# A change to a kernel

A Trainium2 kernel in raw Bass. Each change is traced through the code before it is run; then its result is given, and at the end why.

## The inputs

From the reference program:

~~~python
kernel_name = 'mk_macaron_d1_jaxref_r8_032874'
_drawn_inputs = setup_inputs
def setup_inputs(seed: int=0):
    np.random.seed(seed)
    _w = jnp.asarray
    def _L0_attn_setup():
        import jax, jax.numpy as jnp
        import numpy as np
        BATCH, SEQ, D_MODEL, N_HEADS, D_HEAD = (2, 256, 256, 16, 128)
        ATTN_SCALE = np.sqrt(D_HEAD).astype(np.float32)
        IGNORE = jnp.float32(-100000.0)
        key = jax.random.key(seed)
        ks = jax.random.split(key, 5)
        init = 1.0 / np.sqrt(D_MODEL)
        return {'x': jax.random.normal(ks[0], (BATCH, SEQ, D_MODEL), jnp.float32), 'W_Q': jax.random.normal(ks[1], (N_HEADS, D_MODEL, D_HEAD), jnp.float32) * init, 'W_K': jax.random.normal(ks[2], (N_HEADS, D_MODEL, D_HEAD), jnp.float32) * init, 'W_V': jax.random.normal(ks[3], (N_HEADS, D_MODEL, D_HEAD), jnp.float32) * init, 'W_O': jax.random.normal(ks[4], (N_HEADS, D_HEAD, D_MODEL), jnp.float32) * init, 'b_Q': jnp.zeros((N_HEADS, D_HEAD), jnp.float32), 'b_K': jnp.zeros((N_HEADS, D_HEAD), jnp.float32), 'b_V': jnp.zeros((N_HEADS, D_HEAD), jnp.float32), 'b_O': jnp.zeros((D_MODEL,), jnp.float32)}
    _L0_attn_in = _L0_attn_setup()
    def _L0_ffn_setup():
        import jax, jax.numpy as jnp
        import numpy as np
        H = 256
        E = 8
        TOP_K = 2
        I_MOE = 176
        I_SH = 704
        BS, NT = (2, 64)
        key = jax.random.key(seed)
        ks = jax.random.split(key, 7)
        s = lambda d: (1.0 / np.sqrt(d)).astype(np.float32)
        return {'hidden_states': jax.random.normal(ks[0], (BS, NT, H), jnp.float32), 'gate_w': jax.random.normal(ks[1], (E, H), jnp.float32) * s(H), 'w1': jax.random.normal(ks[2], (E, 2 * I_MOE, H), jnp.float32) * s(H), 'w2': jax.random.normal(ks[3], (E, H, I_MOE), jnp.float32) * s(I_MOE), 'shared_gate_up_w': jax.random.normal(ks[4], (2 * I_SH, H), jnp.float32) * s(H), 'shared_down_w': jax.random.normal(ks[5], (H, I_SH), jnp.float32) * s(I_SH), 'shared_gate_w': jax.random.normal(ks[6], (1, H), jnp.float32) * s(H)}
    _L0_ffn_in = _L0_ffn_setup()
    _d = {'L0_attn_x': _L0_attn_in['x'], 'L0_attn_W_Q': _L0_attn_in['W_Q'], 'L0_attn_W_K': _L0_attn_in['W_K'], 'L0_attn_W_V': _L0_attn_in['W_V'], 'L0_attn_W_O': _L0_attn_in['W_O'], 'L0_attn_b_Q': _L0_attn_in['b_Q'], 'L0_attn_b_K': _L0_attn_in['b_K'], 'L0_attn_b_V': _L0_attn_in['b_V'], 'L0_attn_b_O': _L0_attn_in['b_O'], 'L0_ffn_gate_w': _L0_ffn_in['gate_w'], 'L0_ffn_w1': _L0_ffn_in['w1'], 'L0_ffn_w2': _L0_ffn_in['w2'], 'L0_ffn_shared_gate_up_w': _L0_ffn_in['shared_gate_up_w'], 'L0_ffn_shared_down_w': _L0_ffn_in['shared_down_w'], 'L0_ffn_shared_gate_w': _L0_ffn_in['shared_gate_w']}
    _x0 = _d['L0_attn_x']
    _d['L0_attn_x'] = jax.random.normal(jax.random.fold_in(jax.random.key(seed), 1), (4, 256, 256), dtype=_x0.dtype)
    del _x0
    return _d
def setup_inputs(seed=0):
    import zlib
    import numpy as np
    out = dict(_drawn_inputs(seed))
    spreads = {'L0_attn_b_Q': (0.0, 0.1),
     'L0_attn_b_K': (0.0, 0.1),
     'L0_attn_b_V': (0.0, 0.1),
     'L0_attn_b_O': (0.0, 0.1)}
    factors = {}
    for name, (base, spread) in spreads.items():
        noise = np.random.default_rng([zlib.crc32(name.encode()), seed]).standard_normal(out[name].shape)
        drawn = base * np.exp(spread * noise) if base else spread * noise
        out[name] = jnp.asarray(drawn.astype(out[name].dtype))
    for name, factor in factors.items():
        out[name] = (out[name] * factor).astype(out[name].dtype)
    return out
~~~

## The kernel

This version passes the check below. Parts that the changes do not touch are left out, as marked.

~~~python
import numpy as np
import concourse.bass as bass
from concourse import mybir
from contextlib import ExitStack
FP32 = mybir.dt.float32
FP32R = mybir.dt.float32r
BF16 = mybir.dt.bfloat16
I32 = mybir.dt.int32
ALU = mybir.AluOpType
ACT = mybir.ActivationFunctionType
AX = mybir.AxisListType
P = 128
BATCH, SEQ, D = 4, 256, 256
TOK = BATCH * SEQ
NT = TOK // P
KD = D // P
HALF = 512
# ... lines 18 to 28 stand in the diff
NG = NE + 1
NH, DH = 16, 128
NP = NH // 2
NM = TOP_K * NT + NE - 1
# ... lines 33 to 38 stand in the diff
YR = 6
NST = 4
NIN = 8
EPS = 1e-5
IGNORE = -100000.0
BIG = 3.0e38
INV_SCALE = 1.0 / float(np.sqrt(np.float32(DH)))
# ... lines 46 to 56 left out
C_ID = 0
# ... lines 58 to 92 left out
def macaron(nc, x_in, consts, wgate, wgu, wd, w1, w2, wqkv, wo, bqkv, bo, out):
    ctx = ExitStack()
    with ctx:
        def sbuf(name, shape, dt=FP32, stack=ctx):
            return stack.enter_context(nc.sbuf_tensor(name, shape, dt))
        def sem(name):
            return ctx.enter_context(nc.semaphore(name))
# ... lines 100 to 105 left out
        xT_h = sbuf("xT_h", [P, KD, TOK], FP32R)
        xT_l = sbuf("xT_l", [P, KD, TOK], FP32R)
        wg_h = sbuf("wg_h", [P, KD, P], FP32R)
        wg_l = sbuf("wg_l", [P, KD, P], FP32R)
# ... lines 110 to 112 left out
        wgu_h, wd_h, w1_h, area_h = weights("h", FP32R, ctx)
        with ExitStack() as raw_stack:
            wgu_r, wd_r, w1_r, area_r = weights("r", FP32, raw_stack)
        wgu_l, wd_l, w1_l, area_l = weights("l", FP32R, ctx)
        rank_w = sbuf("rank_w", [P, 2, P], BF16)
# ... lines 118 to 121 left out
        bank = [ctx.enter_context(nc.psum_tensor(f"bank{b}", [P, HALF], FP32)) for b in range(8)]
        ident = cst[:, C_ID:C_ID + P]
# ... lines 124 to 141 left out
        s_proj = sem("a_proj")
# ... lines 143 to 145 left out
        def attn_w(t, kind):
            if kind == "w":
                return t[:, 0:QKV].rearrange("p (t k e) -> p t k e", t=3, k=KD)
            if kind == "z":
                return t[:, QKV:QKV + 2 * TOK].rearrange("p (h n) -> p h n", h=2)
            return t[:, QKV + 2 * TOK:QKV + 2 * TOK + 2 * D].rearrange("p (h n) -> p h n", h=2)
        def split_matmuls(pe, psum, lhs, rhs, first, last):
# ... lines 153 to 161 stand in the diff
        def norm_stat(dve, s, j):
            dve.bn_stats(stats[:, j, :], x_res[:, j, :]).then_inc(s["stats"], 1)
        def norm_aggr(dve, s, half):
# ... lines 165 to 171 left out
        def norm_rstd(pool, s, half):
            js = slice(half * HT, (half + 1) * HT)
            pool.wait_ge(s["mv"], (half + 1) * HT)
            pool.tensor_tensor(rstd[:, js], mv[:, js, 1], power[:, 0, :], ALU.add).then_inc(s["rstd"], 1)
            pool.wait_ge(s["rstd"], 2 * half + 1)
            pool.tensor_tensor(rstd[:, js], rstd[:, js], power[:, 1, :], ALU.pow).then_inc(s["rstd"], 1)
        def norm_apply(dve, s, half):
            dve.wait_ge(s["rstd"], 2 * half + 2)
            for j in range(half * HT, (half + 1) * HT):
                dve.tensor_scalar(xn[:, j, :], x_res[:, j, :], mv[:, j, 0:1], rstd[:, j:j + 1],
                                  ALU.subtract, ALU.mult).then_inc(s["xn"], 1)
# ... lines 183 to 190 left out
        def norm_high(act, s, half, banks):
            for k in range(KD):
                act.wait_ge(s["xt"], KD * half + k + 1)
                act.activation(xT_h[:, k, half * HALF:(half + 1) * HALF], bank[banks[k]][:, :],
                               ACT.Copy).then_inc(s["xth"], 1)
        def norm_low(dve, s, half, banks):
            cols = slice(half * HALF, (half + 1) * HALF)
            for k in range(KD):
                dve.wait_ge(s["xth"], KD * half + k + 1)
                dve.tensor_tensor(xT_l[:, k, cols], bank[banks[k]][:, :], xT_h[:, k, cols].bitcast(FP32),
                                  ALU.subtract).then_inc(s["xtl"], 1)
        def norm_wait(pe, s, half):
            pe.wait_ge(s["xth"], KD * (half + 1))
            pe.wait_ge(s["xtl"], KD * (half + 1))
        norm1, norm2, norm3 = norm_sems("norm1"), norm_sems("norm2"), norm_sems("norm3")
        def ffn(tag, first, n, after):
            y_in, in_uses = list(y_before), list(in_before)
            loc = ExitStack()
# ... lines 209 to 217 stand in the diff
                hs = [sb(f"hs{b}", [P, HALF]) for b in range(2)]
                hT_h = sb("hT_h", [P, SC, HALF], FP32R)
                hT_l = sb("hT_l", [P, SC, HALF], FP32R)
                rows = sb("rows", [P, 4, D])
# ... lines 222 to 224 left out
                assert len(ye) == YR
                xeT_h = [sb(f"xeT_h{b}", [P, KD * P], FP32R) for b in range(2)]
                xeT_l = [sb(f"xeT_l{b}", [P, KD * P], FP32R) for b in range(2)]
                row_hot = rows[:, :, :].rearrange("p a b -> p (a b)").bitcast(BF16).rearrange("p (a b) -> p a b", b=P)
                assert row_hot.shape[1] == TOK // P * TOP_K
                token_hot = sb("token_hot", [P, TOP_K * NT, 2, NM], BF16)
                slot_row = sb("slot_row", [P, TOP_K * NT], I32)
                slot_tile = sb("slot_tile", [P, TOP_K * NT], I32)
# ... lines 233 to 240 stand in the diff
                sel = sb("sel", [P, TOP_K, NT, NE])
                tok_f = sel[:, :, :, :].rearrange("p t a b -> p (t a b)")[:, 0:NM]
                assigned = sb("assigned", [P, NT + 1, NE], BF16)
# ... lines 244 to 247 left out
                assert NT == NE
# ... lines 249 to 252 left out
                slot_f = sb("slot_f", [P, TOP_K * NT])
                slot_i = sb("slot_i", [P, TOP_K * NT], I32)
# ... lines 255 to 294 left out
                s_th = sem(f"s_th_{tag}")
                s_thh = sem(f"s_thh_{tag}")
                s_thl = sem(f"s_thl_{tag}")
                s_ed = sem(f"s_ed_{tag}")
                s_ye = sem(f"s_ye_{tag}")
                s_add = s_adds[tag]
                s_out = None if first else sem("s_out")
# ... lines 302 to 331 left out
                def job_high(act, q):
                    _, raw, high, _ = jobs[q]
                    act.wait_ge(s_in[q % NIN], 16 * (in_uses[q % NIN] + q // NIN + 1))
                    act.activation(flat(high), flat(raw), ACT.Copy).then_inc(s_wh, 1)
                def job_low(eng, q, done):
                    _, raw, high, low = jobs[q]
                    eng.wait_ge(s_wh, q + 1)
                    eng.tensor_tensor(flat(low), flat(raw), flat(high).bitcast(FP32), ALU.subtract).then_inc(done, 1)
# ... lines 340 to 350 left out
                def attention_high(act, t):
# ... lines 352 to 354 left out
                    act.activation(area_h[:, cols], w_raw[:, cols], ACT.Copy).then_inc(s_qh, 2)
# ... lines 356 to 362 left out
                def run_sp(sp):
# ... lines 364 to 370 left out
                    for q, (src, raw, _, _) in enumerate(jobs):
                        if not first and q == 0:
                            sp.wait_ge(s_proj, PROJ * NP)
# ... lines 374 to 441 left out
                def run_act(act):
# ... lines 443 to 445 left out
                    if first:
                        act.wait_ge(s_gate_in, 16)
                        act.activation(flat(wg_h[:, :, :]), wg_raw, ACT.Copy).then_inc(s_gh, 1)
# ... lines 449 to 451 left out
                    def logits_out(half):
                        act.wait_ge(s_lgt, half + 1)
                        for a in range(2):
                            act.activation(lgT[2 * half + a][0:NG, :], bank[6][0:NG, a * D:(a + 1) * D],
                                           ACT.Copy).then_inc(s_lgt_sb, 1)
# ... lines 457 to 465 left out
                    def shared_high(c):
# ... lines 467 to 469 left out
                        product = shared_product(c)
                        act.activation(hT_h[0:product.shape[0], c % SC, :], product, ACT.Copy).then_inc(s_hh, 1)
                    def tile_high(m, b):
                        act.wait_ge(s_tx, m + 1)
                        act.activation(xeT_h[b][:, :], bank[b][:, 0:KD * P], ACT.Copy).then_inc(s_txh, 1)
# ... lines 475 to 509 left out
                    shared_high(8)
                    shared_silu(9)
                    tile_high(0, 0)
                    shared_high(9)
# ... lines 514 to 520 stand in the diff
                    def tile_out(m, b):
                        act.wait_ge(s_ed, m + 1)
                        if m >= YR:
                            act.wait_ge(s_yst[m % YR], 16 * ring_uses(m, YR))
                        act.activation(ye[m % YR][:, :], bank[6 + b][:, 0:D], ACT.Copy).then_inc(s_ye, 1)
# ... lines 526 to 542 left out
                def run_dve(dve):
# ... lines 544 to 551 left out
                    def route():
# ... lines 553 to 559 left out
                        link(dve.scalar_tensor_tensor(dl[:, :, :], sel[:, 0], -BIG, dl[:, :, :], ALU.mult, ALU.add))
                        link(dve.tensor_reduce(best2[:, :], dl[:, :, :], op=ALU.max, axis=AX.X))
                        assert steps[0] == R1
# ... lines 563 to 566 left out
                        dve.tensor_tensor(assigned[:, 0:NT, :], sel[:, 0], sel[:, 1], ALU.add).then_inc(s_assigned, 1)
                    def shared_mul(c):
                        dve.wait_ge(s_silu, c + 1)
                        product = shared_product(c)
                        dve.tensor_tensor(product, hs[c % 2][0:product.shape[0], :], product,
                                          ALU.mult).then_inc(s_hm, 1)
                    def shared_low(c):
# ... lines 574 to 580 stand in the diff
                        dve.scalar_tensor_tensor(x_res[:, j, :], bank[6 + j % 2][:, 0:D], gates_r[:, 1, j:j + 1],
                                                 x_res[:, j, :], ALU.mult, ALU.add).then_inc(s_dnv, 1)
                    def slots():
                        dve.wait_ge(s_rank, 1)
# ... lines 585 to 588 left out
                        link(dve.tensor_reduce(tiles_of[:, :], cmp[:, :, :], op=ALU.add, axis=AX.X))
# ... lines 590 to 592 left out
                        link(dve.tensor_reduce(base[:, :], cmp[:, :, :], op=ALU.add, axis=AX.X))
                        link(dve.scalar_tensor_tensor(slot[:, :, :],
                                                      base[:, :].unsqueeze(1).to_broadcast([P, NT, NE]), float(P),
                                                      rank[:, 0:NT, :], ALU.mult, ALU.add))
# ... lines 597 to 600 left out
                        dve.tensor_reduce(slot_f[:, :], sel[:, :, :, :].rearrange("p t a b -> p (t a) b"),
                                          op=ALU.add, axis=AX.X).then_inc(s_route, 1)
# ... lines 603 to 649 left out
                    def tile_low(m, b):
                        dve.wait_ge(s_txh, m + 1)
                        dve.tensor_tensor(xeT_l[b][:, :], bank[b][:, 0:KD * P], xeT_h[b][:, :].bitcast(FP32),
                                          ALU.subtract).then_inc(s_txl, 1)
# ... lines 654 to 656 left out
                    if first:
# ... lines 658 to 666 left out
                        dve.tensor_tensor(flat(wg_l[:, :, :]), wg_raw, flat(wg_h[:, :, :]).bitcast(FP32),
                                          ALU.subtract).then_inc(s_gl, 1)
# ... lines 669 to 717 left out
                    lows_of("out3")
                    shared_mul(9)
                    tile_low(0, 0)
# ... lines 721 to 727 stand in the diff
                        dve.tensor_tensor(he[b][:, :], he[b][:, :], bank[2 + b][:, IM:2 * IM],
                                          ALU.mult).then_inc(s_em, 1)
                    tile_low(1, 1)
# ... lines 731 to 744 left out
                    def add(h):
                        a, t = divmod(h, TOP_K)
                        for j in (2 * a, 2 * a + 1):
                            if t == 0:
                                dve.wait_ge(s_y[Y_BUF[j]], y_count(j))
                            else:
                                dve.wait_ge(s_add, pair_added(j) - 4 + j % 2 + 1)
                            w = gates_r[:, 0, j:j + 1] if t == 0 else cw2[:, j:j + 1]
                            dve.scalar_tensor_tensor(x_res[:, j, :], y_buf(j)[:, t, :], w, x_res[:, j, :],
                                                     ALU.mult, ALU.add).then_inc(s_add, 1)
                    dve.wait_ge(s_dnv, NT // 2)
                    for c in range(SC + AHEAD, 2 * SC):
                        shared_mul(c)
                        shared_low(c)
                    for a in range(2):
                        for h in range(TOP_K * a, TOP_K * (a + 1)):
                            add(h)
                        if after:
                            dve.wait_ge(s_add, 2 * TOP_K * (a + 1))
# ... lines 764 to 769 left out
                        norm_aggr(dve, after, 0)
                    dve.wait_ge(s_dnv, NT // 2 + 2)
                    for h in range(NT // 2, NT // 2 + TOP_K):
# ... lines 773 to 782 stand in the diff
                def run_pe(pe):
                    if first:
                        pe.wait_ge(s_zero, 1)
                        some = token_hot[:, :, :, :].rearrange("p a b c -> p (a b c)")
                        for _ in range(WARM[0]):
                            pe.matmul(bank[7][:, :], some[:, 0:P], some[:, 0:HALF], start=True, stop=True)
                        pe.wait_ge(s_cst, 16)
# ... lines 790 to 807 stand in the diff
                        if first and c < SC - 1:
                            pe.wait_ge(s_wh, c + 1)
                            wait_low(pe, c)
                        toks = slice(half * HALF, (half + 1) * HALF)
                        for g in range(2 if ch < SC - 1 else 1):
                            if g and between:
                                between()
                            if not first and c == 0 and g == 0:
                                pe.wait_ge(s_ov, BATCH * NP)
                            if c >= 2 and g == 0 and (c - 2) % SC < SC - 1:
# ... lines 818 to 820 left out
                            for k in range(KD):
                                at = ch * CH + (g * KD + k) * P
                                last = split_matmuls(pe, bank[2 * (c % 2) + g][:, :],
                                                     (wgu_h[:, at:at + P], wgu_l[:, at:at + P]),
                                                     (xT_h[:, k, toks], xT_l[:, k, toks]), k == 0, k == KD - 1)
                        last.then_inc(s_up, 1)
                    def shared_down(half, pair):
                        j0 = 4 * half + 2 * pair
                        for cs in (range(SC - 1), range(SC - 1, SC)):
                            for j in (j0, j0 + 1):
                                if pair and cs[0] == 0:
                                    pe.wait_ge(s_dnv, j - 1)
                                toks = slice((j % 4) * P, (j % 4 + 1) * P)
                                for c in cs:
# ... lines 835 to 845 stand in the diff
                        pe.wait_ge(s_lgt_sb, 4)
                        for j in range(NT):
                            last = pe.transpose(bank[4][:, j * NG:(j + 1) * NG],
                                                lgT[j // 2][0:NG, (j % 2) * P:(j % 2 + 1) * P],
                                                cst[0:NG, C_ID:C_ID + NG])
                        last.then_inc(s_logits, 1)
                    def ranks():
                        pe.wait_ge(s_rw, 2 if first else 1)
                        pe.wait_ge(s_assigned, 1)
                        pe.matmul(bank[5][:, 0:(NT + 1) * NE], rank_w[:, 0, :],
                                  assigned[:, :, :].rearrange("p a b -> p (a b)"), start=True, stop=False)
                        for j in range(NT):
                            last = pe.matmul(bank[5][:, (j + 1) * NE:(NT + 1) * NE], rank_w[:, 1, :],
                                             assigned[:, j, :].unsqueeze(1).to_broadcast([P, NT - j, NE]),
                                             start=False, stop=j == NT - 1)
                        last.then_inc(s_rank, 1)
                    def slot_tokens():
                        pe.wait_ge(s_hot, 3)
                        for q in range(TOP_K * NT):
                            last = pe.matmul(bank[5][:, 0:2 * NM], row_hot[:, q, :],
                                             token_hot[:, q, :, :].rearrange("p a b -> p (a b)"),
                                             start=q == 0, stop=q == TOP_K * NT - 1)
                        last.then_inc(s_inv, 1)
                    def tile_in(r, b, q=0):
                        pe.wait_ge(s_xe[r % XR], 16 * (ring_uses(r, XR) + q + 1))
                        for k in range(KD):
                            last = pe.transpose(bank[b][:, k * P:(k + 1) * P],
                                                xe[r % XR][:, k * P:(k + 1) * P], ident)
                        last.then_inc(s_tx, 1)
# ... lines 875 to 879 left out
                    norm_wait(pe, n, 1)
# ... lines 881 to 897 left out
                    def next_experts(m):
                        pe.reg_mov(e_down, e_turn)
                        pe.reg_mov(e_turn, e_up)
                        pe.reg_load(e_up, tile_e[0:1, bass.ds(m, 1)])
                    def up(m, b):
# ... lines 903 to 905 left out
                        for k in range(KD):
                            part = slice(k * P, (k + 1) * P)
                            last = split_matmuls(pe, bank[2 + b][:, 0:2 * IM],
                                                 (xeT_h[b][:, part], xeT_l[b][:, part]),
                                                 (w1_h[:, e, k, :], w1_l[:, e, k, :]), k == 0, k == KD - 1)
# ... lines 911 to 934 stand in the diff
                        inner_turn(m - 1, 1 - b)
                        down(m - 2, b, guard)
# ... lines 937 to 944 stand in the diff
                        wait_low(pe, early + NE - 1)
                    pe.wait_ge(s_expert, 1)
                    for reg in (e_up, e_turn):
                        pe.reg_load(reg, tile_e[0:1, 0:1])
                    up(0, 0)
                    next_experts(1)
                    tile_in(2, 0)
                    pe.wait_ge(s_hl, SC + AHEAD)
                    up(1, 1)
                    next_experts(2)
# ... lines 955 to 986 left out
        def attention():
            loc = ExitStack()
            with loc:
                def sb(name, shape, dt=FP32):
                    return sbuf(f"{name}_a", shape, dt, loc)
                w_h, zT_h, wo_h = [attn_w(area_h, kind) for kind in "wzo"]
                w_l, zT_l, wo_l = [attn_w(area_l, kind) for kind in "wzo"]
# ... lines 994 to 1021 left out
                U = 2 * BATCH
                ORDER = ("A0 A1 A3 A2 O3 V0 S0 S1 B0 S2 V1 T0 S3 V2 B3 T1 M0 B1 B2 T2 M1 S4 T3 M2 S5 S6 "
# ... lines 1024 to 1029 left out
                BANKED = [item for item in ORDER if item[0] in "ABVO"]
                BANK = {item: at % 2 for at, item in enumerate(BANKED)}
# ... lines 1032 to 1037 left out
                def run_sp(sp):
                    sp.wait_ge(n["xt"], KD)
# ... lines 1040 to 1048 left out
                def run_pool(pool):
# ... lines 1050 to 1053 left out
                    def split_qkv(i, c):
# ... lines 1055 to 1057 left out
                        pool.wait_ge(s_proj, PROJ * (i - 1) + last_use)
                        cols = slice(c * PIECE, (c + 1) * PIECE)
                        pool.tensor_tensor(w_flat(w_h)[:, cols], w_raw[:, cols], zero.to_broadcast([P, PIECE]),
                                           ALU.add).then_inc(s_qh, 1)
# ... lines 1062 to 1067 left out
                    def out_bias():
                        pool.wait_ge(s_bo, 16)
                        pool.wait_ge(n["xn"], NT)
                        for bt in range(BATCH):
                            r = x_res[:, 2 * bt:2 * bt + 2, :]
                            pool.tensor_tensor(r, r, bo_sb[:, :].unsqueeze(1).to_broadcast([P, 2, D]),
                                               ALU.add).then_inc(s_bo, 1)
                    def split_out(i, more):
# ... lines 1076 to 1078 left out
                        pool.tensor_tensor(o_flat(wo_h), wo_raw, zero.to_broadcast([P, 2 * D]),
                                           ALU.add).then_inc(s_woh, 1)
                        pool.wait_ge(s_woh, i + 1)
                        pool.tensor_tensor(o_flat(wo_l), wo_raw, o_flat(wo_h).bitcast(FP32),
                                           ALU.subtract).then_inc(s_wol, 1)
# ... lines 1084 to 1115 left out
                def run_act(act):
                    def proj(i, item):
                        act.wait_ge(s_proj, PROJ * i + PROJECTED.index(item) + 1)
                        src = bank[BANK[item]][:, :]
                        x = int(item[1])
                        if item[0] == "V":
                            act.activation(proj_out(item), src, ACT.Copy).then_inc(s_pa, 1)
# ... lines 1123 to 1131 left out
                    def turned(i, u):
                        act.wait_ge(s_pt, U * i + u + 1)
                        act.activation(pT[u % 2][:, :], bank[5 + u % 2][:, 0:3 * P], ACT.Copy).then_inc(s_ptv, 1)
# ... lines 1135 to 1153 left out
                def run_dve(dve):
                    dve.wait_ge(s_adds["f0"], TOP_K * NT)
# ... lines 1156 to 1159 left out
                    def proj(i, item):
                        dve.wait_ge(s_proj, PROJ * i + PROJECTED.index(item) + 1)
# ... lines 1162 to 1165 left out
                        else:
                            dve.tensor_scalar(proj_out(item), src, bias[:, x // 2, x % 2:x % 2 + 1], None,
                                              ALU.add).then_inc(s_pv, 1)
                    def masked(i, u):
                        b = u % NS
                        at = U * i + u
                        dve.wait_ge(s_sc, at + 1)
                        dve.scalar_tensor_tensor(s[b][:, :], bank[3 + u % 2][:, 0:3 * P], -INV_SCALE,
                                                 cst[:, C_MASK:C_MASK + 3 * P], ALU.mult, ALU.max).then_inc(s_sm, 1)
                        dve.wait_ge(s_sm, at + 1)
# ... lines 1176 to 1182 left out
                    def z_low(i, u):
# ... lines 1184 to 1186 left out
                        dve.scalar_tensor_tensor(zT_l[:, h, cols], bank[ZB[u % 2]][:, 0:SEQ],
                                                 bias[:, 2, h:h + 1], zT_h[:, h, cols].bitcast(FP32),
                                                 ALU.add, ALU.subtract).then_inc(s_zl, 1)
                    def added(i, bt):
                        dve.wait_ge(s_o, BATCH * i + bt + 1)
                        r = x_res[:, 2 * bt:2 * bt + 2, :].rearrange("p a b -> p (a b)")
                        dve.tensor_tensor(r, r, bank[BANK[f"O{bt}"]][:, :], ALU.add).then_inc(s_ov, 1)
# ... lines 1194 to 1226 left out
                def run_pe(pe):
                    def bank_free(i, item, fresh):
                        at = BANKED.index(item)
# ... lines 1230 to 1244 left out
                    def proj(i, item, fresh):
                        kind, x = item[0], int(item[1])
                        b = bank[BANK[item]]
                        bank_free(i, item, fresh)
                        if kind == "V":
                            for j in range(2):
                                toks = slice((2 * x + j) * P, (2 * x + j + 1) * P)
                                for k in range(KD):
                                    last = split_matmuls(pe, b[:, j * 2 * DH:(j + 1) * 2 * DH],
                                                         (xT_h[:, k, toks], xT_l[:, k, toks]),
                                                         (w_h[:, 2, k, :], w_l[:, 2, k, :]), k == 0, k == KD - 1)
                        else:
                            t, h, half = x // 2, x % 2, "AB".index(kind)
                            toks = slice(half * HALF, (half + 1) * HALF)
                            w = slice(h * DH, (h + 1) * DH)
                            for k in range(KD):
# ... lines 1261 to 1266 stand in the diff
                        if u == 0:
                            projected(i, "A0", "A1", "A2", "A3")
                        if u == U // 2:
# ... lines 1270 to 1277 left out
                    def turn(i, u):
# ... lines 1279 to 1281 left out
                        for c in range(3):
                            last = pe.transpose(bank[5 + u % 2][:, c * P:(c + 1) * P],
                                                s[u % NS][:, c * P:(c + 1) * P], ident)
                        last.then_inc(s_pt, 1)
# ... lines 1286 to 1300 left out
                    def project(i, bt, fresh=False, end=False):
# ... lines 1302 to 1305 left out
                        if end:
                            assert BANKED[-2] == "O1" and BANK["O1"] == BANK["O3"]
                            pe.wait_ge(s_ov, BATCH * i + 2)
                        else:
                            bank_free(i + (bt == BATCH - 1), f"O{bt}", fresh)
                        for j in range(2):
                            toks = slice((2 * bt + j) * P, (2 * bt + j + 1) * P)
                            for h in range(2):
                                last = split_matmuls(pe, bank[BANK[f"O{bt}"]][:, j * D:(j + 1) * D],
                                                     (zT_h[:, h, toks], zT_l[:, h, toks]),
                                                     (wo_h[:, h, :], wo_l[:, h, :]), h == 0, h == 1)
# ... lines 1317 to 1323 stand in the diff
                            if fresh and item == "B0":
                                norm_wait(pe, n, 1)
                            if item == "V0":
                                pe.wait_ge(s_ql, 2 * i + 2)
                            if kind in "ABV":
                                proj(i, item, fresh)
                            elif item == "O3":
                                if not fresh:
# ... lines 1332 to 1338 stand in the diff
                    norm_turn(pe, norm3, 0, (3, 4))
                    project(NP - 1, BATCH - 1, end=True)
            return run_sp, run_pool, run_act, run_dve, run_pe
# ... lines 1342 to 1363 left out
def kernel(**inputs):
    import concourse.bacc as bacc
    from concourse.bass_utils import run_bass_kernel_spmd
    def chunks(w, rows, p):
        w = w.reshape(*w.shape[:-2], rows // p, p, w.shape[-1])
        return np.moveaxis(w, -2, 0)
    a = {k.removeprefix("L0_"): np.asarray(v) for k, v in inputs.items()}
    gu = a["ffn_shared_gate_up_w"].reshape(2, ISH, KD, P)
    whole = (SC - 1) * P
# ... lines 1373 to 1379 stand in the diff
        return w.transpose(0, 3, 2, 1, 4)
    arrays = {
        "x_in": chunks(a["attn_x"].reshape(TOK, D), TOK, P),
        "consts": constants(),
        "wgate": chunks(gate.T, D, P).reshape(P, KD * P),
# ... lines 1385 to 1391 stand in the diff
        "bo": a["attn_b_O"],
    }
    nc = bacc.Bacc("TRN2", target_bir_lowering=False, num_devices=1)
    ins, aps = {}, {}
    for name, arr in arrays.items():
        arr = np.ascontiguousarray(arr)
        ins[f"in_{name}"] = arr
        aps[name] = nc.dram_tensor(f"in_{name}", arr.shape, mybir.dt.from_np(arr.dtype), kind="ExternalInput").ap()
    aps["out"] = nc.dram_tensor("out_0", (P, NT, D), FP32, kind="ExternalOutput").ap()
    macaron(nc, **aps)
    r = run_bass_kernel_spmd(nc, [ins], core_ids=[0])
    return r.results[0]["out_0"].reshape(P, NT, D).transpose(1, 0, 2).reshape(BATCH, SEQ, D)
~~~

## The check

Each version is built for the chip and then run in the instruction-level simulator with its race detector on. The run must end, and the outputs must be finite and agree with the reference within bounds. A version can fail by a data race, a semaphore race, a deadlock, NaN or inf, wrong values, a read of memory that it has not written, or a refusal by the build. The simulator fills memory that was never written with NaN and refuses most reads of bytes that still belong to an earlier tile.

## Change 1, to the kernel above

~~~diff
--- before.py
+++ after.py
@@ -18,11 +18,11 @@
 NE = 8
 TOP_K = 2
 IM = 176
-IC = IM // 2
 ISH = 704
 SC = -(-ISH // P)
 LASTW = ISH - (SC - 1) * P
 assert 2 * LASTW == P
+I1, I2 = IM - LASTW, LASTW
 CH = 2 * KD * P
 WGU = 2 * KD * ISH
 STW = 3 * D
@@ -33,6 +33,7 @@
 VOID = -(-NM // NT) * NT
 AHEAD = 4
 WARM = (24, 4, 8)
+ENTRY = {True: (10, 24), False: (0, 8)}
 STEPS = 6
 OUT_LAG = 9
 XR = 6
@@ -153,9 +154,12 @@
             pe.matmul(psum, lhs[0], rhs[0], start=first, stop=False)
             pe.matmul(psum, lhs[0], rhs[1], start=False, stop=False)
             return pe.matmul(psum, lhs[1], rhs[0], start=False, stop=last)
-        def keep_warm(pe, b, count):
+        def stacked_matmuls(pe, psum, both, high, low):
+            pe.matmul(psum, both, high, start=False, stop=False)
+            return pe.matmul(psum, both, low, start=False, stop=True)
+        def keep_warm(pe, b, count, at=0):
             for _ in range(count):
-                pe.matmul(bank[b][:, 0:2 * P], rank_w[:, 0, :], rank_w[:, :, :].rearrange("p a b -> p (a b)"),
+                pe.matmul(bank[b][:, at:at + 2 * P], rank_w[:, 0, :], rank_w[:, :, :].rearrange("p a b -> p (a b)"),
                           start=True, stop=True)
         def norm_sems(tag):
             return {n: sem(f"{n}_{tag}") for n in ("stats", "mv", "rstd", "xn", "xt", "xth", "xtl")}
@@ -209,9 +213,9 @@
             with loc:
                 def sb(name, shape, dt=FP32):
                     return sbuf(f"{name}_{tag}", shape, dt, loc)
-                w2_h = area_h[0:IC, :].rearrange("p (e c d) -> p e c d", e=NE, c=2)
-                w2_l = area_l[0:IC, :].rearrange("p (e c d) -> p e c d", e=NE, c=2)
-                w2_r = area_r[0:IC, :].rearrange("p (e c d) -> p e c d", e=NE, c=2)
+                w2_h = area_h[:, :].rearrange("p (e c d) -> p e c d", e=NE, c=2)
+                w2_l = area_l[:, :].rearrange("p (e c d) -> p e c d", e=NE, c=2)
+                w2_r = area_r[:, :].rearrange("p (e c d) -> p e c d", e=NE, c=2)
                 wg_tile = sb("wg_tile", [P, max(KD * P, TOP_K * NT * NM)])
                 wg_raw = wg_tile[:, 0:KD * P]
                 tile_hot = wg_tile[:, 0:TOP_K * NT * NM].rearrange("p (a b) -> p a b", b=NM)
@@ -233,8 +237,8 @@
                 place = sb("place", [P, NM], I32)
                 tok_i = sb("tok_i", [P, NM], I32)
                 he = [sb(f"he{b}", [P, IM]) for b in range(2)]
-                heT_h = [sb(f"heT_h{b}", [IC, 2 * P], FP32R) for b in range(2)]
-                heT_l = [sb(f"heT_l{b}", [IC, 2 * P], FP32R) for b in range(2)]
+                heT_h = [sb(f"heT_h{b}", [P, 2 * P], FP32R) for b in range(2)]
+                heT_l = [sb(f"heT_l{b}", [I1, P], FP32R) for b in range(2)]
                 lg = sb("lg", [P, NT, NG])
                 dl = sb("dl", [P, NT, NE])
                 sc = sb("sc", [P, NT, NE])
@@ -514,7 +518,7 @@
                     tile_high(1, 1)
                     def inner_high(m, b):
                         act.wait_ge(s_th, m + 1)
-                        act.activation(heT_h[b][:, :], bank[4 + b][0:IC, 0:2 * P], ACT.Copy).then_inc(s_thh, 1)
+                        act.activation(heT_h[b][:, :], bank[4 + b][:, 0:2 * P], ACT.Copy).then_inc(s_thh, 1)
                     def inner_silu(m, b):
                         act.wait_ge(s_eu, m + 1)
                         act.activation(he[b][:, :], bank[2 + b][:, 0:IM], ACT.Silu).then_inc(s_es, 1)
@@ -574,7 +578,8 @@
                         dve.wait_ge(s_hh, c + 1)
                         product = shared_product(c)
                         w = product.shape[0]
-                        dve.tensor_tensor(hT_l[0:w, c % SC, :], product, hT_h[0:w, c % SC, :].bitcast(FP32),
+                        low = hT_l[:, c % SC, :] if w == P else hT_h[P - w:P, c % SC, :]
+                        dve.tensor_tensor(low, product, hT_h[0:w, c % SC, :].bitcast(FP32),
                                           ALU.subtract).then_inc(s_hl, 1)
                     def shared_out(j):
                         dve.wait_ge(s_dn, j + 1)
@@ -721,7 +726,9 @@
                     shared_low(9)
                     def inner_low(m, b):
                         dve.wait_ge(s_thh, m + 1)
-                        dve.tensor_tensor(heT_l[b][:, :], bank[4 + b][0:IC, 0:2 * P], heT_h[b][:, :].bitcast(FP32),
+                        dve.tensor_tensor(heT_h[b][0:I2, P:2 * P], bank[4 + b][I2:P, P:2 * P],
+                                          heT_h[b][I2:P, P:2 * P].bitcast(FP32), ALU.subtract).then_inc(s_thl, 1)
+                        dve.tensor_tensor(heT_l[b][:, :], bank[4 + b][0:I1, 0:P], heT_h[b][0:I1, 0:P].bitcast(FP32),
                                           ALU.subtract).then_inc(s_thl, 1)
                     def inner_mul(m, b):
                         dve.wait_ge(s_es, m + 1)
@@ -773,10 +780,10 @@
                         add(h)
                     if after:
                         norm_apply(dve, after, 0)
-                    for h in range(NT // 2 + TOP_K, NT):
-                        add(h)
+                    add(NT - 2)
                     if after:
                         norm_low(dve, after, 0, (4, 5))
+                    add(NT - 1)
                     dve.wait_ge(s_add, TOP_K * NT)
                     for j in (NT - 2, NT - 1):
                         shared_out(j)
@@ -790,18 +797,22 @@
                         norm_turn(pe, n, 0, (0, 1))
                         for _ in range(WARM[1]):
                             pe.matmul(bank[7][:, :], some[:, 0:P], some[:, 0:HALF], start=True, stop=True)
-                        norm_wait(pe, n, 0)
                         pe.wait_ge(s_gh, 1)
                         pe.wait_ge(s_gl, 1)
-                    else:
-                        norm_wait(pe, n, 0)
                     def logits(half):
                         if half:
                             pe.wait_ge(s_lgt_sb, 2)
                         toks = slice(half * HALF, (half + 1) * HALF)
                         for k in range(KD):
-                            last = split_matmuls(pe, bank[6][:, :], (wg_h[:, k, :], wg_l[:, k, :]),
-                                                 (xT_h[:, k, toks], xT_l[:, k, toks]), k == 0, k == KD - 1)
+                            if half == 0:
+                                pe.wait_ge(n["xth"], k + 1)
+                            pe.matmul(bank[6][:, :], wg_h[:, k, :], xT_h[:, k, toks], start=k == 0, stop=False)
+                            pe.matmul(bank[6][:, :], wg_l[:, k, :], xT_h[:, k, toks], start=False, stop=False)
+                        for k in range(KD):
+                            if half == 0:
+                                pe.wait_ge(n["xtl"], k + 1)
+                            last = pe.matmul(bank[6][:, :], wg_h[:, k, :], xT_l[:, k, toks],
+                                             start=False, stop=k == KD - 1)
                         last.then_inc(s_lgt, 1)
                     def shared_up(c, between=None):
                         half, ch = divmod(c, SC)
@@ -835,11 +846,13 @@
                                     if j == 4 * half:
                                         pe.wait_ge(s_hh, SC * half + c + 1)
                                         pe.wait_ge(s_hl, SC * half + c + 1)
-                                    w = P if c < SC - 1 else LASTW
-                                    last = split_matmuls(pe, bank[6 + j % 2][:, 0:D],
-                                                         (hT_h[0:w, c, toks], hT_l[0:w, c, toks]),
-                                                         (wd_h[0:w, c, :], wd_l[0:w, c, :]),
-                                                         c == 0, c == SC - 1)
+                                    y = bank[6 + j % 2][:, 0:D]
+                                    if c < SC - 1:
+                                        split_matmuls(pe, y, (hT_h[:, c, toks], hT_l[:, c, toks]),
+                                                      (wd_h[:, c, :], wd_l[:, c, :]), c == 0, False)
+                                    else:
+                                        last = stacked_matmuls(pe, y, hT_h[:, c, toks],
+                                                               wd_h[:, c, :], wd_l[:, c, :])
                                 if c == SC - 1:
                                     last.then_inc(s_dn, 1)
                     def route_turn():
@@ -911,24 +924,22 @@
                         last.then_inc(s_eu, 1)
                     def inner_turn(m, b):
                         pe.wait_ge(s_em, m + 1)
-                        for c in range(2):
-                            last = pe.transpose(bank[4 + b][0:IC, c * P:(c + 1) * P],
-                                                he[b][:, c * IC:(c + 1) * IC], ident)
-                        last.then_inc(s_th, 1)
+                        pe.transpose(bank[4 + b][:, 0:P], he[b][:, 0:P], ident)
+                        pe.transpose(bank[4 + b][:, P:2 * P],
+                                     he[b][:, IM - P:IM], ident).then_inc(s_th, 1)
                     def down(m, b, guard=True, more=True):
                         e = expert(e_down)
                         pe.wait_ge(s_thh, m + 1)
-                        pe.wait_ge(s_thl, m + 1)
+                        pe.wait_ge(s_thl, 2 * (m + 1))
                         if guard:
                             pe.wait_ge(s_ye, m - 1)
-                        for c in range(2):
-                            part = slice(c * P, (c + 1) * P)
-                            last = split_matmuls(pe, bank[6 + b][:, 0:D],
-                                                 (heT_h[b][:, part], heT_l[b][:, part]),
-                                                 (w2_h[:, e, c, :], w2_l[:, e, c, :]), c == 0, c == 1)
-                            if c == 0 and more:
-                                next_experts(m + 3)
-                        last.then_inc(s_ed, 1)
+                        y = bank[6 + b][:, 0:D]
+                        split_matmuls(pe, y, (heT_h[b][0:I1, 0:P], heT_l[b][:, :]),
+                                      (w2_h[0:I1, e, 0, :], w2_l[0:I1, e, 0, :]), True, False)
+                        if more:
+                            next_experts(m + 3)
+                        stacked_matmuls(pe, y, heT_h[b][:, P:2 * P],
+                                        w2_h[:, e, 1, :], w2_l[:, e, 1, :]).then_inc(s_ed, 1)
                     def step(m, r, b, guard=True, q=0):
                         tile_in(r + 1, 1 - b, q)
                         up(m, b)
@@ -937,8 +948,10 @@
                     assert AHEAD == 4
                     pe.wait_ge(s_silu, SC + AHEAD - 1)
                     tile_in(0, 0)
+                    keep_warm(pe, 0, ENTRY[first][0], 2 * P)
                     pe.wait_ge(s_hl, SC + AHEAD - 1)
                     tile_in(1, 1)
+                    keep_warm(pe, 1, ENTRY[first][1], 2 * P)
                     pe.wait_ge(s_silu, SC + AHEAD)
                     if first:
                         pe.wait_ge(s_wh, early + NE)
@@ -1261,6 +1274,22 @@
                                 last = split_matmuls(pe, b[:, :], (w_h[:, t, k, w], w_l[:, t, k, w]),
                                                      (xT_h[:, k, toks], xT_l[:, k, toks]), k == 0, k == KD - 1)
                         last.then_inc(s_proj, 1)
+                    def first_two():
+                        assert ORDER[:2] == ["A0", "A1"] and BANK["A0"] != BANK["A1"]
+                        toks = slice(0, HALF)
+                        for h in range(2):
+                            w, b = slice(h * DH, (h + 1) * DH), bank[BANK[f"A{h}"]]
+                            for k in range(KD):
+                                pe.wait_ge(n["xth"], k + 1)
+                                pe.matmul(b[:, :], w_h[:, 0, k, w], xT_h[:, k, toks], start=k == 0, stop=False)
+                                pe.matmul(b[:, :], w_l[:, 0, k, w], xT_h[:, k, toks], start=False, stop=False)
+                        for h in range(2):
+                            w, b = slice(h * DH, (h + 1) * DH), bank[BANK[f"A{h}"]]
+                            for k in range(KD):
+                                pe.wait_ge(n["xtl"], k + 1)
+                                last = pe.matmul(b[:, :], w_h[:, 0, k, w], xT_l[:, k, toks],
+                                                 start=False, stop=k == KD - 1)
+                            last.then_inc(s_proj, 1)
                     def scores(i, u):
                         bt, h = unit(u)
                         b = bank[3 + u % 2]
@@ -1317,7 +1346,9 @@
                         last.then_inc(s_o, 1)
                     def body(i, fresh):
                         pe.wait_ge(s_ql, 2 * i + 1)
-                        for item in ORDER:
+                        if fresh:
+                            first_two()
+                        for item in ORDER[2:] if fresh else ORDER:
                             kind, x = item[0], int(item[1])
                             if fresh and item == "V0":
                                 norm_turn(pe, n, 1, (5, 6))
@@ -1332,7 +1363,6 @@
                                     project(i - 1, x)
                             else:
                                 {"S": scores, "T": turn, "M": mix, "O": project}[kind](i, x)
-                    norm_wait(pe, n, 0)
                     body(0, True)
                     with pe.Fori(1, NP) as i:
                         body(i, False)
@@ -1373,7 +1403,10 @@
     gu = np.concatenate([
         gu[:, :whole].reshape(2, SC - 1, P, KD, P).transpose(4, 1, 0, 3, 2).reshape(P, -1),
         gu[::-1, whole:].transpose(3, 2, 0, 1).reshape(P, -1)], 1)
-    dn = np.concatenate([a["ffn_shared_down_w"], np.zeros((D, SC * P - ISH), np.float32)], 1)
+    dn = np.concatenate([a["ffn_shared_down_w"], a["ffn_shared_down_w"][:, whole:]], 1)
+    w2 = a["ffn_w2"].transpose(0, 2, 1)
+    w2 = np.stack([np.concatenate([w2[:, :I1], np.zeros((NE, P - I1, D), np.float32)], 1),
+                   np.concatenate([w2[:, I1:], w2[:, I1:]], 1)], 1)
     gate = np.concatenate([a["ffn_gate_w"], a["ffn_shared_gate_w"], np.zeros((P - NG, D), np.float32)], 0)
     def heads(w):
         w = w.reshape(NP, 2, KD, P, DH)
@@ -1385,7 +1418,7 @@
         "wgu": gu,
         "wd": chunks(dn.T, SC * P, P),
         "w1": chunks(a["ffn_w1"].transpose(0, 2, 1), D, P),
-        "w2": chunks(a["ffn_w2"].transpose(0, 2, 1), IM, IC),
+        "w2": w2.transpose(2, 0, 1, 3),
         "wqkv": np.stack([heads(a[f"attn_W_{t}"]) for t in "QKV"], 2).reshape(NP, P, -1),
         "wo": a["attn_W_O"].reshape(NP, 2, DH, D).transpose(0, 2, 1, 3).reshape(NP, P, 2 * D),
         "bqkv": np.stack([a[f"attn_b_{t}"].T for t in "QKV"], 1),
~~~

### Trace

1. Hunks in order.
- Constants: `IC` goes; `I1, I2 = IM - LASTW, LASTW` with SC = 6, LASTW = 704 − 640 = 64, so I1 = 112, I2 = 64. `ENTRY` is added.
- `stacked_matmuls` is new; `keep_warm` gains a column offset `at`.
- `w2_h/l/r` views widen from 88 to 128 partitions.
- `heT_h` becomes [128, 256], `heT_l` [112, 128].
- `inner_high` copies `bank[4 + b][:, 0:2 * P]` on all partitions.
- `shared_low` sends the last chunk's low part to `hT_h[64:128]`.
- `inner_low` becomes two ops, each adding 1 to `s_thl`.
- `add(NT - 1)` moves behind `norm_low`.
- `norm_wait(pe, n, 0)` leaves `run_pe`; `logits` waits per k on `xth`, `xtl`; bank 6.
- `shared_down` uses `stacked_matmuls` for c = 5; banks 6, 7.
- `inner_turn` and `down`: new transposes, `s_thl` wait doubled.
- `keep_warm` into columns 256:512 of banks 0 and 1 after `tile_in`.
- Attention: `first_two`, `ORDER[2:]`, `norm_wait` removed.
- Host layouts of `dn` and `w2`.

2. Expert arithmetic. The first transpose puts features 0..127 on partitions 0..127, columns 0:128. The second takes `he[b][:, 48:176]`, so partitions 64..127 of columns 128:256 hold features 112..175. `inner_high` writes all of `heT_h[b]`. The first op of `inner_low` overwrites `heT_h[b][0:64, 128:256]` with the low part of features 112..175. The host's chunk 1 is `w2[:, I1:]` twice, so both halves meet rows 112..175. `stacked_matmuls` gives (low + high) times w high, plus the same times w low; the extra low·low term is a true term. Chunk 0 uses rows `0:I1` on both sides. Features 0..111 and 112..175 are each counted once.

3. Host shapes. `w2` is [8, 176, 256], stacked to [8, 2, 128, 256], transposed to [128, 8, 2, 256], which matches `"p (e c d)"` with 4096 floats per partition as before. `dn` has 704 + 64 = 768 = SC·P columns. Partitions 88..127 of the area views are now loaded; the `jobs` list that uses `w2_r` is left out.

4. Operands of the new VectorE ops. In the first op of `inner_low` both inputs start at partition 64, one in PSUM, and the output starts at 0 with 64 partitions. In `shared_low` the output starts at 64 and `hT_h` at 0; `shared_product` is left out. The Trainium skill, "VectorE: DVE Perf Modes", states that the back end compares the start partitions of SBUF inputs; each op has one SBUF input. On a 64-partition shift between input and output the Trainium skill does not say, so this stays an open build risk.

5. Counts on `s_thl`. m = 0 brings it to 2, m = 1 to 4, and the last tile, NM = 23, m = 22, to 46. `down` waits `2 * (m + 1)`: 2, 4, 46. The two ops touch different bytes and follow `s_thh`. Other waits on `s_thl`, if any, are in left-out lines. Does `inner_turn(m)` overwrite bank 4 + b under `inner_low(m - 2)`? In `step(m)`, `inner_turn(m - 1, 1 - b)` follows `down(m - 3)` of the step before, which waited for both ops of tile m − 3. That guard also covers `inner_high` rewriting `heT_h`, through the chain `s_th`.

6. Shared down. For c = 5, `hT_h[0:64]` is written by `shared_high`, `hT_h[64:128]` by `shared_low` under the same name, and `pe.wait_ge(s_hl, SC * half + c + 1)` precedes the read. `wd` rows 64..127 of chunk 5 now repeat the weights instead of zeros. `last` is set exactly when `c == SC - 1`. `hT_l[:, 5]` is no longer written and no longer read in printed lines. The half-1 rewrite of partitions 64..127 at c = 11 follows `s_hh`, which the write to partitions 0..63 raises.

7. Moved `add(7)`. The old loop ran h = 6, 7. `add(7)` has a = 3, t = 1 and keeps its `s_add` waits. `norm_low` touches `xT_l` and banks 4, 5, not `x_res`. It needs `xth` of `after`, which hangs on `norm_apply(dve, after, 0)`, issued earlier. `dve.wait_ge(s_add, 16)` still follows all adds. No cycle appears in printed lines.

8. `logits`. For half 0 the waits are `xth` 1, 2 and `xtl` 1, 2, the same final values as `norm_wait(pe, n, 0)`. One `start`, at k = 0, opens bank 6. For a later FFN the first matmul into bank 6 now waits only on `xth >= 1`. Its last reader would be attention's `turned` on `bank[5 + u % 2]`, on ScalarE ahead of `norm_high`; that order is in left-out lines. The call order after `logits(0)` is left out too; any `shared_up` after it inherits both waits.

9. `first_two`. Two groups are open in banks 0 and 1, asserted different. `s_proj` rises to 1, then 2, in the order A0, A1. `bank_free(i, item, fresh)` is skipped, and its body is left out. Earlier, `xtl >= 2` implied nothing about `add(7)` beyond VectorE order, and the banks 0, 1 were last read for chunk 10 of the shared product, whose `s_hh` and `s_hl` counts `shared_down` waited on. `pe.wait_ge(s_ql, 1)` still guards the weights. The norm's banks are (4, 5), clear of both.

10. `keep_warm` at expert entry. `tile_in(0, 0)` writes `bank[0][:, 0:256]` and its last transpose adds 1 to `s_tx`. ScalarE's `tile_high(0, 0)` waits `s_tx >= 1` and reads `bank[0][:, 0:KD * P]`; VectorE's `tile_low` reads the same after `s_txh`. TensorE goes straight on with `keep_warm(pe, 0, ENTRY[first][0], 2 * P)`: 10 matmuls in the first FFN into `bank[0][:, 256:512]`, all 128 partitions. Do they wait for the readers? No wait stands between `tile_in(0, 0)` and these matmuls, and `tile_high` waits on nothing that follows them. The columns are disjoint, but the bank and the four quadrants are the same. The Trainium skill, "PSUM — Partial Sum Buffer", states that a TensorE write and another engine's read in one bank and quadrant collide even at disjoint columns, and that guards go by bank, not by address.

11. Bank 1 repeats the pattern: `tile_in(1, 1)` raises `s_tx` to 2, `tile_high(1, 1)` reads `bank[1][:, 0:256]`, and 24 matmuls (8 in the second FFN) write `bank[1][:, 256:512]` with no wait on `s_txh` or `s_txl`. Separately, bank 0 at columns 256:512 held a shared-up product; `s_silu >= 9` and `s_hl >= 9` cover chunk 8, the bank 0 and bank 1 readers respectively if `silu` reads group 0, which is left out. The `start=True` only clears written-bits, and transposed data stays readable.

12. Weighing. The arithmetic, layouts and semaphore counts of steps 2 to 9 close. The partition shift of step 4 would be met first but is only possible. The accesses of steps 10 and 11 are unordered on every schedule and fall in one bank and quadrant set. The remaining doubt is whether the detector judges PSUM by bank or by bytes; by bytes the version would likely pass. The forecast is a PSUM bank conflict on bank 0 between `keep_warm` and `tile_high(0, 0)` in the first FFN.

Verdict before the run: it fails with a data race (chance of passing: 42 in 100).

### Result

The version failed with a data race.

~~~text
PsumBankConflict: PSUM bank conflict (core 0): Activation READ(bank0) and the earlier PE WRITE(bank0) both use PSUM bank 0, partitions 0-31, and nothing orders them: the earlier instruction is PE instruction #283 and engine Activation is only synchronized with PE instructions through #273.
Prior Instruction I-3019 :  PE Matmult out=[dt.float32@bank0_set+256:[[512, 128], [1, 256]]] in=[dt.bfloat16@rank_w_set:[[256, 128], [1, 256]], dt.bfloat16@rank_w_set:[[256, 128], [1, 128]]] start_tensor_calc=True stop_tensor_calc=True tile_size=(128, 128) tile_position=(0, 0) 
Current Instruction I-959 : ACT Activation wait:S[s_tx_f0]>=1 out=[dt.float32r@xeT_h0_f0_set:[[256, 128], [1, 256]]] in=[dt.float32@bank0_set:[[512, 128], [1, 256]], 0, 1, 0] func=ActivationFunctionType.Copy  update:S[s_txh_f0]++1
~~~

## Trying a fix

Step 10 found this: `I-959`, waiting `s_tx_f0>=1`, is `tile_high(0, 0)`; its synchronization stops at PE #273, and ten `keep_warm` matmuls reach #283, `I-3019` at `bank0_set+256`. Step 11's bank 1 is mended likewise. Warming before each transpose reuses the existing bank guards.

~~~diff
--- before.py
+++ after.py
@@ -948,9 +948,9 @@
                     assert AHEAD == 4
                     pe.wait_ge(s_silu, SC + AHEAD - 1)
+                    keep_warm(pe, 0, ENTRY[first][0], 2 * P)
                     tile_in(0, 0)
-                    keep_warm(pe, 0, ENTRY[first][0], 2 * P)
                     pe.wait_ge(s_hl, SC + AHEAD - 1)
+                    keep_warm(pe, 1, ENTRY[first][1], 2 * P)
                     tile_in(1, 1)
-                    keep_warm(pe, 1, ENTRY[first][1], 2 * P)
                     pe.wait_ge(s_silu, SC + AHEAD)
                     if first:
~~~

The last transpose of each `tile_in` now follows the warming matmuls, so `s_tx` orders both before the readers. The new risk is that the warming no longer follows the `s_xe` waits; `s_silu >= 9` and `s_hl >= 9` likely cover the chunk 8 readers of banks 0 and 1. No count or space changes. A hidden fault may remain in the earlier bank 6 write of `logits` or the partition shifts, so a pass is likely but not certain. Chance of passing: 77 in 100.

The patched version passed the check.

The pass confirms that `tile_in` after `keep_warm`, on banks 0 and 1, leaves no conflict that the check finds, though the patched version was not run on a chip. It cures the fault without a new wait, and all warming matmuls remain. It gives up the overlap of each warm-up with the readers of the tile transposed into the same bank. That `s_silu` and `s_hl` cover the chunk 8 readers rested on left-out lines; neither of the two moves was tested alone.

## Why change 1 failed

The deciding rule, in the message and in the Trainium skill, "PSUM — Partial Sum Buffer", is that two engines must be ordered per bank and 32-partition quadrant, whatever the columns. By that page a chip raises `PSUM_COLLISION` when the two accesses overlap in time, and the colliding read mostly returns wrong data. Before the change no warm-up stood directly after `tile_in(0, 0)` or `tile_in(1, 1)`.

The trace in hindsight. Step 10 decided it, and it holds. The bank 1 conflict of step 11 is not in the message; the patched version orders those matmuls too. The message settles the doubt of step 12: for two engines in PSUM the detector judges by bank and partitions, not by bytes. The patched version keeps the 64-partition shifts of step 4, so the build accepts them. Steps 5 and 8 to 11 rested partly on left-out lines; the pass raised no fault there.

To carry over. When matmuls are added into spare columns of a PSUM bank, list every ScalarE or VectorE read or write of that bank and quadrant, and look for a semaphore wait, direct or through a chain, that orders each against the new writes; disjoint columns give no protection.
